# A change to a kernel

A Trainium2 kernel in Tile for eight cores. Each change is traced through the code before it is run; then its result is given, and at the end why.

## The inputs

From the reference program:

~~~python
kernel_name = 'mk_cond_resid_d1_seqx_r4_8c6c49'
_drawn_inputs = setup_float32
def setup_float32(seed: int=0):
    np.random.seed(seed)
    _w = jnp.asarray
    def _rec_inputs():
        import jax
        import jax.numpy as jnp
        _rk = jax.random.key(0)
        x = -0.0002928 + 1 * jax.random.normal(jax.random.fold_in(_rk, 1), (64, 64, 256), jnp.float32)
        _lenS = 64 - jax.random.randint(jax.random.fold_in(_rk, 7), (64,), 0, max(1, 64 // 4) + 1, jnp.int32)
        _lenS2 = 64 - jax.random.randint(jax.random.fold_in(_rk, 8), (64,), 0, max(1, 64 // 4) + 1, jnp.int32)
        cond_256 = -0.106481 + 1.03144 * jax.random.normal(jax.random.fold_in(_rk, 11), (64, 64), jnp.float32)
        return (x, cond_256)
    x, cond_256 = _rec_inputs()
    def _L0_cond_setup():
        import jax, jax.numpy as jnp
        import numpy as np
        TOP_K = 2
        EPS = 1e-06
        B, S, H, G, E, M = (2, 512, 256, 64, 8, 512)
        key = jax.random.key(0)
        ks = jax.random.split(key, 16)
        s_h = 1.0 / np.sqrt(H)
        s_g = 1.0 / np.sqrt(G)
        s_m = 1.0 / np.sqrt(M)
        return {'x': jax.random.normal(ks[0], (B, S, H), jnp.float32), 'genre_embed': jax.random.normal(ks[1], (B, 1, G), jnp.float32), 'rms_w': jnp.ones((H,), jnp.float32), 'wg_W': jax.random.normal(ks[2], (H, E), jnp.float32) * s_h, 'wg_b': jnp.zeros((E,), jnp.float32), 'gg_W': jax.random.normal(ks[3], (G, E), jnp.float32) * s_g, 'gg_b': jnp.zeros((E,), jnp.float32), 'W1': jax.random.normal(ks[4], (E, H, M), jnp.float32) * s_h, 'b1': jnp.zeros((E, M), jnp.float32), 'W2': jax.random.normal(ks[5], (E, M, M), jnp.float32) * s_m, 'b2': jnp.zeros((E, M), jnp.float32), 'W3': jax.random.normal(ks[6], (E, M, H), jnp.float32) * s_m, 'b3': jnp.zeros((E, H), jnp.float32)}
    _L0_cond_all = _L0_cond_setup()
    _L0_cond_in = {k: v for k, v in _L0_cond_all.items() if k in ('rms_w', 'wg_W', 'wg_b', 'gg_W', 'gg_b', 'W1', 'b1', 'W2', 'b2', 'W3', 'b3')}
    del _L0_cond_all
    return {'x': x, 'cond_256': cond_256, 'L0_cond_rms_w': _L0_cond_in['rms_w'], 'L0_cond_wg_W': _L0_cond_in['wg_W'], 'L0_cond_wg_b': _L0_cond_in['wg_b'], 'L0_cond_gg_W': _L0_cond_in['gg_W'], 'L0_cond_gg_b': _L0_cond_in['gg_b'], 'L0_cond_W1': _L0_cond_in['W1'], 'L0_cond_b1': _L0_cond_in['b1'], 'L0_cond_W2': _L0_cond_in['W2'], 'L0_cond_b2': _L0_cond_in['b2'], 'L0_cond_W3': _L0_cond_in['W3'], 'L0_cond_b3': _L0_cond_in['b3']}
def setup_float32(seed=0):
    import zlib
    import numpy as np
    out = dict(_drawn_inputs(seed))
    spreads = {'L0_cond_rms_w': (1.0, 0.2),
     'L0_cond_wg_b': (0.0, 0.1),
     'L0_cond_gg_b': (0.0, 0.1),
     'L0_cond_b1': (0.0, 0.32),
     'L0_cond_b2': (0.0, 0.1),
     'L0_cond_b3': (0.0, 0.1)}
    factors = {}
    for name, (base, spread) in spreads.items():
        noise = np.random.default_rng([zlib.crc32(name.encode()), seed]).standard_normal(out[name].shape)
        drawn = base * np.exp(spread * noise) if base else spread * noise
        out[name] = jnp.asarray(drawn.astype(out[name].dtype))
    for name, factor in factors.items():
        out[name] = (out[name] * factor).astype(out[name].dtype)
    return out
def setup_inputs():
    return {k: jnp.asarray(v).astype(jnp.bfloat16) for k, v in setup_float32(0).items()}
~~~

## The kernel

This version passes the check below.

~~~python
from contextlib import ExitStack
from concourse import mybir
from concourse.masks import make_identity
from concourse.libnrt import (
    PhysicalAddress, get_dma_mask_from_physical, logical_to_physical_core_id)
BF = mybir.dt.bfloat16
F32 = mybir.dt.float32
I32 = mybir.dt.int32
U16 = mybir.dt.uint16
ALU = mybir.AluOpType
AF = mybir.ActivationFunctionType
AX = mybir.AxisListType
E, H, M, G = 8, 256, 512, 64
TT = 4
CAP = 64
GROUPS = [list(range(8))]
NF = 4
ALL, HA, HB = (0, 4), (0, 2), (2, 4)
PARTS = (HA, HB)
GRPS = [(p, ALL) for p in range(NF // 2)] + [(p, ts) for ts in PARTS for p in range(NF // 2, E // 2)]
UNITS = [(2 * p + i, ts) for p, ts in GRPS for i in range(2)]
NU = len(UNITS)
OVF_MARK, OVF_AT = 0, 2
NW = NF + 2 * (E - NF)
RANKS = (0, 1, 4, 5, 2, 3, 6, 7)
RECV = {HA: ((0, 4), (4, 8)), HB: ((0, 2), (2, 4), (4, 8))}
def input_shard_spec():
    return {"x": (None, ("core_b", "core_a", "hbm"), None)}
def kernel(tc, ins, outs):
    nc = tc.nc
    out = outs[0]
    x = ins["x"]
    cond = ins["cond_256"]
    rms = ins["L0_cond_rms_w"]
    wgW, wgb = ins["L0_cond_wg_W"], ins["L0_cond_wg_b"]
    ggW, ggb = ins["L0_cond_gg_W"], ins["L0_cond_gg_b"]
    W1, b1 = ins["L0_cond_W1"], ins["L0_cond_b1"]
    W2, b2 = ins["L0_cond_W2"], ins["L0_cond_b2"]
    W3, b3 = ins["L0_cond_W3"], ins["L0_cond_b3"]
    with (
        tc.sbuf_pool(name="const", bufs=1) as cp,
        tc.sbuf_pool(name="work", bufs=2) as wp,
        tc.psum_pool(name="acc", bufs=1) as accp,
        tc.psum_pool(name="ps", bufs=6) as psp,
        nc.allow_non_contiguous_dma("small parameter loads"),
        ExitStack() as stack,
    ):
        ET = mybir.EngineType
        stack.enter_context(tc.manual_schedule(engines={ET.PE, ET.DVE, ET.Activation, ET.Pool}))
        x_sb = cp.tile([128, TT, H], BF, name="x_sb")
        nc.sync.dma_start(out=x_sb[:].rearrange("p t d -> p (t d)"), in_=x.rearrange("b (g t) d -> (b g) (t d)", g=2))
        ident = cp.tile([128, 128], BF, name="ident")
        make_identity(nc, ident[:])
        cond_sb = cp.tile([64, G], BF, name="cond_sb")
        gg_sb = cp.tile([G + 2, E], BF, name="gg_sb")
        wg_sb = cp.tile([128, 2, E], BF, name="wg_sb")
        rms_sb = cp.tile([128, 2], BF, name="rms_sb")
        prm = cp.tile([80, 128], BF, name="prm")
        b3_sb = cp.tile([E, H], BF, name="b3_sb")
        wrm = cp.tile([128, 2], F32, name="wrm")
        nc.vector.memset(wrm[:], 0.0)
        nc.scalar.activation(wrm[:, 1:2], wrm[:, 0:1], AF.Exp)
        w1 = [cp.tile([128, 2, M], BF, name=f"w1_{e}") for e in range(E)]
        w2 = [cp.tile([128, 4, M], BF, name=f"w2_{e}") for e in range(E)]
        w3 = [cp.tile([128, 4, H], BF, name=f"w3_{e}") for e in range(E)]
        def load_w(w, W, e):
            nc.sync.dma_start(out=w[e][:], in_=W[e].rearrange("(k p) m -> p k m", p=128))
        nc.sync.dma_start(out=wg_sb[:], in_=wgW.rearrange("(k p) e -> p k e", p=128))
        nc.gpsimd.dma_start(out=rms_sb[:], in_=rms.rearrange("(k p) -> p k", p=128))
        load_w(w1, W1, 0)
        nc.sync.dma_start(out=cond_sb[:], in_=cond[:, :])
        nc.gpsimd.dma_start(out=gg_sb[0:G, :], in_=ggW[:, :])
        nc.gpsimd.dma_start(out=gg_sb[G:G + 1, :], in_=wgb.rearrange("(o e) -> o e", o=1))
        nc.gpsimd.dma_start(out=gg_sb[G + 1:G + 2, :], in_=ggb.rearrange("(o e) -> o e", o=1))
        load_w(w1, W1, 1)
        nc.sync.dma_start(out=prm[0:32, :], in_=b1.rearrange("e (t p) -> (e t) p", p=128))
        nc.sync.dma_start(out=prm[32:64, :], in_=b2.rearrange("e (t p) -> (e t) p", p=128))
        load_w(w2, W2, 0)
        nc.sync.dma_start(out=prm[64:80, :], in_=b3.rearrange("e (t p) -> (e t) p", p=128))
        nc.gpsimd.dma_start(out=b3_sb[:], in_=b3[:, :])
        for i in range(2, E + 2):
            if i < E:
                load_w(w1, W1, i)
            load_w(w3, W3, i - 2)
            if i <= E:
                load_w(w2, W2, i - 1)
        engs = {"pe": nc.tensor, "act": nc.scalar, "dve": nc.vector}
        creg, nreg, wreg = {}, {}, {}
        def const_regs(nm):
            for v, r in creg[nm].items():
                engs[nm].reg_mov(r, v)
        for nm, eng in engs.items():
            creg[nm] = {v: eng.alloc_register(f"{nm}_c{v}") for v in (1, 128, CAP, TT, 2)}
            if nm != "pe":
                const_regs(nm)
            wreg[nm] = [eng.alloc_register(f"{nm}_w{i}") for i in range(4)]
            nreg[nm] = eng.alloc_register(f"{nm}_n")
        wid = cp.tile([1, 12], F32, name="wid")
        widc = cp.tile([1, 12], F32, name="widc")
        nc.gpsimd.memset(wid[:], 1.0)
        ones = cp.tile([128, 128], BF, name="ones")
        nc.vector.memset(ones[:], 1.0)
        mhalf = cp.tile([128, TT], F32, name="mhalf")
        nc.vector.memset(mhalf[:], -0.5)
        cT = cp.tile([G + 2, 64, 2], BF, name="cT")
        nc.vector.memset(cT[G:G + 2], 1.0)
        yT = []
        for i in range(2):
            yT.append([])
            for hh in range(2):
                t = cp.tile([128, TT, 128], BF, name=f"yT{i}{hh}")
                nc.vector.memset(t[:], 0.0)
                yT[i].append(t)
        tri = cp.tile([128, 128], BF, name="tri")
        nc.gpsimd.affine_select(
            out=tri[:], in_=ones[:], compare_op=ALU.is_gt, fill=0.0, base=0,
            pattern=[[1, 128]], channel_multiplier=-1,
        )
        io_i = cp.tile([128, CAP], I32, name="io_i")
        nc.gpsimd.iota(io_i[:], pattern=[[1, CAP]], base=1, channel_multiplier=0)
        def warm(n):
            wt = psp.tile([128, 512], F32, name="wt", tag="ps")
            for i in range(n):
                nc.tensor.matmul(wt[:, 0:128], lhsT=ident[:], rhs=ident[:], start=True, stop=True)
        acc = [accp.tile([128, 2, H], F32, name=f"acc{i}") for i in range(2)]
        def resid(b):
            nc.tensor.matmul(acc[b][:], lhsT=ident[:], rhs=x_sb[:, b:4:2, :],
                             start=True, stop=False, skip_group_check=True)
        ss = cp.tile([128, TT], F32, name="ss")
        junk = [cp.tile([128, H], F32, name=f"junk{t}") for t in range(TT)]
        def square_act(t):
            nc.scalar.activation(junk[t][:], x_sb[:, t, :], AF.Square, accum_out=ss[:, t:t + 1])
        def square_dve(t):
            nc.vector.scalar_tensor_tensor(
                junk[t][:], x_sb[:, t, :], 1.0, x_sb[:, t, :], op0=ALU.mult, op1=ALU.mult, accum_out=ss[:, t:t + 1])
        cT_ps = psp.tile([64, 64], BF, name="cT_ps", tag="ps")
        xT_ps = [psp.tile([128, 2, 128], BF, name=f"xT_ps{t}", tag="ps") for t in range(TT)]
        xT = [cp.tile([128, 2, 128], BF, name=f"xT{t}") for t in range(TT)]
        order = (0, 1, 3, 2)
        for t in order:
            for k in range(2):
                nc.tensor.transpose(xT_ps[t][:, k, :], x_sb[:, t, k * 128:(k + 1) * 128], ident[:])
        nc.tensor.transpose(cT_ps[:], cond_sb[:], ident[0:64, 0:64])
        wf = cp.tile([128, 2, E], F32, name="wf")
        whl = cp.tile([128, 2, 2, E], BF, name="whl")
        rstd = cp.tile([128, TT], F32, name="rstd")
        ms = cp.tile([128, TT], F32, name="ms")
        square_act(0)
        square_act(2)
        square_dve(1)
        square_dve(3)
        nc.vector.tensor_scalar(ms[:], ss[:], 1e-6 * H, None, op0=ALU.add)
        nc.gpsimd.tensor_tensor(rstd[:], ms[:], mhalf[:], op=ALU.pow)
        nc.scalar.copy(xT[0][:], xT_ps[0][:])
        nc.vector.tensor_copy(xT[1][:], xT_ps[1][:])
        nc.scalar.copy(xT[3][:], xT_ps[3][:])
        nc.vector.tensor_tensor(wf[:], wg_sb[:], rms_sb[:].unsqueeze(2).to_broadcast([128, 2, E]), op=ALU.mult)
        nc.vector.tensor_copy(xT[2][:], xT_ps[2][:])
        nc.vector.tensor_copy(whl[:, :, 0, :], wf[:])
        nc.vector.tensor_tensor(whl[:, :, 1, :], wf[:], whl[:, :, 0, :], op=ALU.subtract)
        nc.vector.tensor_copy(cT[0:G], cT_ps[:].unsqueeze(2).to_broadcast([64, 64, 2]))
        io64 = cp.tile([128, CAP], BF, name="io64")
        nc.vector.tensor_copy(io64[:], io_i[:])
        io8 = cp.tile([128, E], F32, name="io8")
        nc.vector.tensor_scalar(io8[:], io_i[:, 0:E], -1.0, None, op0=ALU.add)
        lg_ps = psp.tile([128, TT, E], F32, name="lg_ps", tag="ps")
        for t in order:
            for i, (hl, k) in enumerate(((0, 0), (0, 1), (1, 0), (1, 1))):
                nc.tensor.matmul(lg_ps[:, t, :], lhsT=xT[t][:, k, :], rhs=whl[:, k, hl, :],
                                 start=(i == 0), stop=(i == 3))
        gl_ps = psp.tile([128, E], F32, name="gl_ps", tag="ps")
        nc.tensor.matmul(gl_ps[:], lhsT=cT[:].rearrange("g a b -> g (a b)"), rhs=gg_sb[:], start=True, stop=True)
        gl = cp.tile([128, E], F32, name="gl")
        nc.scalar.copy(gl[:], gl_ps[:])
        resid(0)
        resid(1)
        warm(8)
        lgs = cp.tile([128, TT, E], F32, name="lgs")
        logit = cp.tile([128, TT, E], F32, name="logit")
        m8 = cp.tile([128, TT, 8], F32, name="m8")
        idx = cp.tile([128, TT, 8], U16, name="idx")
        nc.vector.scalar_tensor_tensor(lgs[:], lg_ps[:], H ** 0.5, rstd[:].unsqueeze(2).to_broadcast([128, TT, E]),
                                       op0=ALU.mult, op1=ALU.mult)
        nc.vector.tensor_tensor(logit[:], lgs[:], gl[:].unsqueeze(1).to_broadcast([128, TT, E]), op=ALU.add)
        for t in range(TT):
            nc.vector.max(m8[:, t, :], logit[:, t, :])
        for t in range(TT):
            nc.vector.max_index(idx[:, t, :], m8[:, t, :], logit[:, t, :])
        dl = cp.tile([128, TT, E], F32, name="dl")
        nc.gpsimd.tensor_tensor(dl[:], logit[:], m8[:, :, 0:1].to_broadcast([128, TT, E]), op=ALU.subtract)
        ex = cp.tile([128, TT, E], F32, name="ex")
        nc.scalar.activation(ex[:], dl[:], AF.Exp)
        eq = cp.tile([128, 2, TT, E], BF, name="eq")
        nc.vector.tensor_tensor(
            eq[:], idx[:, :, 0:2].rearrange("p t j -> p j t").unsqueeze(3).to_broadcast([128, 2, TT, E]),
            io8[:].unsqueeze(1).unsqueeze(1).to_broadcast([128, 2, TT, E]), op=ALU.is_equal)
        mask = cp.tile([128, TT, E], BF, name="mask")
        nc.vector.tensor_tensor(mask[:], eq[:, 0], eq[:, 1], op=ALU.add)
        const_regs("pe")
        cum_ps = psp.tile([128, TT * E], F32, name="cum_ps", tag="ps")
        cnt_ps = psp.tile([1, TT, E], F32, name="cnt_ps", tag="ps")
        for j in range(2):
            nc.tensor.matmul(cnt_ps[:].rearrange("p t e -> p (t e)"), lhsT=ones[:, 0:1],
                             rhs=eq[:, j].rearrange("p t e -> p (t e)"), start=(j == 0), stop=(j == 1))
        for j in range(2):
            nc.tensor.matmul(cum_ps[:], lhsT=tri[:], rhs=eq[:, j].rearrange("p t e -> p (t e)"),
                             start=(j == 0), stop=(j == 1))
        prm_ps = psp.tile([128, 80], BF, name="prm_ps", tag="ps")
        nc.tensor.transpose(prm_ps[:], prm[:], ident[0:80, 0:80])
        warm(7)
        mflat = mask[:].rearrange("p t e -> p (t e)")
        valm = cp.tile([128, TT, E], BF, name="valm")
        words = [cp.tile([1, 4], F32, name="words0"), cp.tile([1, 4], I32, name="words1")]
        nc.vector.tensor_reduce(wid[:, 0:NF], cnt_ps[:].rearrange("p t e -> p e t")[:, 0:NF, :], axis=AX.X, op=ALU.max)
        nc.vector.tensor_reduce(wid[:, NF:NW].rearrange("p (h e) -> p h e", h=2),
                                cnt_ps[:].rearrange("p (h t) e -> p h e t", h=2)[:, :, NF:E, :], axis=AX.X, op=ALU.max)
        nc.vector.scalar_tensor_tensor(
            valm[:].rearrange("p t e -> p (t e)"), cum_ps[:], 1.0, mflat, op0=ALU.add, op1=ALU.mult)
        most = cp.tile([1, 1], I32, name="most")
        nc.vector.tensor_reduce(most[:], wid[:], axis=AX.X, op=ALU.max)
        nc.vector.tensor_scalar(widc[:], wid[:], float(CAP), 1.0, op0=ALU.min, op1=ALU.max)
        def build_P(P, p, t0, t1):
            n = t1 - t0
            nc.vector.tensor_tensor(
                P[:, t0:t1], valm[:, t0:t1, 2 * p:2 * p + 2].unsqueeze(3).to_broadcast([128, n, 2, CAP]),
                io64[:].unsqueeze(1).unsqueeze(1).to_broadcast([128, n, 2, CAP]), op=ALU.is_equal)
        def build_Pw(p, P):
            Pw = wp.tile([128, TT, 2, CAP], BF, name="Pw")
            nc.gpsimd.tensor_tensor(
                Pw[:], P[:], cw[:, :, 2 * p:2 * p + 2].unsqueeze(3).to_broadcast([128, TT, 2, CAP]), op=ALU.mult)
            return Pw
        P0 = wp.tile([128, TT, 2, CAP], BF, name="P")
        def build_P0(e, t0, t1):
            n = t1 - t0
            nc.vector.tensor_tensor(
                P0[:, t0:t1, e, :], valm[:, t0:t1, e:e + 1].to_broadcast([128, n, CAP]),
                io64[:].unsqueeze(1).to_broadcast([128, n, CAP]), op=ALU.is_equal)
        build_P0(0, 0, TT)
        nc.vector.scalar_tensor_tensor(words[0][:], widc[:, 4:8], 256.0, widc[:, 0:4], op0=ALU.mult, op1=ALU.add)
        build_P0(1, 0, 2)
        nc.vector.scalar_tensor_tensor(words[1][:], widc[:, 8:12], 65536.0, words[0][:], op0=ALU.mult, op1=ALU.add)
        build_P0(1, 2, TT)
        xg0 = [wp.tile([128, TT, 128], BF, name=f"xg{k}_4") for k in range(2)]
        bias = cp.tile([128, 80], F32, name="bias")
        nc.scalar.copy(bias[:], prm_ps[:])
        for e in range(2):
            for k in range(2):
                d_ps = psp.tile([128, TT, CAP], F32, name="d_ps0", tag="ps")
                for t in range(TT):
                    nc.tensor.matmul(d_ps[:, t, :], lhsT=x_sb[:, t, k * 128:(k + 1) * 128],
                                     rhs=P0[:, t, e, :], start=True, stop=True)
                (nc.scalar.copy if k == 0 else nc.vector.tensor_copy)(xg0[k][:, :, e * CAP:(e + 1) * CAP], d_ps[:])
        warm(3)
        P1 = wp.tile([128, TT, 2, CAP], BF, name="P")
        build_P(P1, 1, 0, 2)
        def load_widths():
            for nm, eng in engs.items():
                eng.reg_load(wreg[nm], words[1][0:1, 0:4])
        def shapes(nm, eng, u):
            return eng.shape_register(2 * (u % 8)), eng.shape_register(2 * (u % 8) + 1)
        def set_width(u):
            t0, t1 = UNITS[u][1]
            for nm, eng in engs.items():
                c = creg[nm]
                nv = nreg[nm]
                w = UNITS[u][0] + (E - NF if t0 == 2 else 0)
                eng.reg_alu(nv, wreg[nm][w % 4], 8 * (w // 4), ALU.logical_shift_right)
                eng.reg_alu(nv, nv, 255, ALU.bitwise_and)
                eng.move_shape(list(shapes(nm, eng, u)),
                               [[(c[1], nv), (c[128], c[t1 - t0]), (c[1], c[1]), (c[1], c[1])],
                                [(c[1], nv), (c[CAP], c[t1 - t0]), (c[1], c[1]), (c[1], c[1])]])
        def evac(on_act, o, osh, i, bcol, u, relu):
            eng = nc.scalar if on_act else nc.vector
            sh = shapes(None, eng, u)
            o, i = o.shape_from_register(sh[osh]), i.shape_from_register(sh[1])
            if on_act:
                nc.scalar.activation(o, i, AF.Relu if relu else AF.Identity, bias=bcol)
            elif relu:
                nc.vector.tensor_scalar(o, i, bcol, 0.0, op0=ALU.add, op1=ALU.max)
            else:
                nc.vector.tensor_scalar(o, i, bcol, None, op0=ALU.add)
        xgs, Pws, h1s, h2s, PTs, yss = {}, {}, {}, {}, {}, {}
        def sel(p, half):
            if half == 0:
                P = wp.tile([128, TT, 2, CAP], BF, name="P")
                build_P(P, p, 0, 2)
                Pws[p] = P
            else:
                P = Pws[p]
                build_P(P, p, 2, 4)
                Pws[p] = (P, build_Pw(p, P))
        def disp(p, ts):
            P = Pws[p][0]
            n = ts[1] - ts[0]
            xg = []
            for k in range(2):
                d_ps = psp.tile([128, n, 128], F32, name="d_ps", tag="ps")
                for t in range(*ts):
                    nc.tensor.matmul(d_ps[:, t - ts[0], :], lhsT=x_sb[:, t, k * 128:(k + 1) * 128],
                                     rhs=P[:, t, :, :].rearrange("p e c -> p (e c)"), start=True, stop=True)
                g = wp.tile([128, n, 128], BF, name=f"xg{k}_{n}")
                (nc.vector.tensor_copy if k == 0 else nc.scalar.copy)(g[:], d_ps[:])
                xg.append(g[:])
            for q, sub in GRPS:
                if q == p and ts[0] <= sub[0] and sub[1] <= ts[1]:
                    xgs[q, sub] = [g[:, sub[0] - ts[0]:sub[1] - ts[0], :] for g in xg]
        def l1(u):
            e, ts = UNITS[u]
            n, sh = ts[1] - ts[0], shapes(None, nc.tensor, u)
            xg, e2 = xgs[e // 2, ts], e % 2
            h1s[u] = []
            for mt in range(4):
                hp = psp.tile([128, n, CAP], F32, name="hp", tag="ps")
                for k in range(2):
                    nc.tensor.matmul(hp[:].shape_from_register(sh[1]), lhsT=w1[e][:, k, mt * 128:(mt + 1) * 128],
                                     rhs=xg[k][:, :, e2 * CAP:(e2 + 1) * CAP].shape_from_register(sh[0]),
                                     start=(k == 0), stop=(k == 1))
                h1 = wp.tile([128, n, CAP], BF, name=f"h1_{mt}_{n}")
                evac(mt % 2 == 0 or (mt == 1 and u < 2), h1[:], 1, hp[:], bias[:, e * 4 + mt:e * 4 + mt + 1], u, True)
                h1s[u].append(h1)
        def l2(u):
            e, ts = UNITS[u]
            n, sh = ts[1] - ts[0], shapes(None, nc.tensor, u)
            h1 = h1s[u]
            h2s[u] = []
            for mt in range(4):
                hp = psp.tile([128, n, CAP], F32, name="hp", tag="ps")
                for k in range(4):
                    nc.tensor.matmul(hp[:].shape_from_register(sh[1]), lhsT=w2[e][:, k, mt * 128:(mt + 1) * 128],
                                     rhs=h1[k][:].shape_from_register(sh[1]), start=(k == 0), stop=(k == 3))
                h2 = wp.tile([128, n, CAP], BF, name=f"h2_{mt}_{n}")
                evac(mt % 2 == 0, h2[:], 1, hp[:], bias[:, 32 + e * 4 + mt:32 + e * 4 + mt + 1], u, True)
                h2s[u].append(h2)
        def l3(u):
            e, ts = UNITS[u]
            n, sh = ts[1] - ts[0], shapes(None, nc.tensor, u)
            h2, p, e2 = h2s[u], e // 2, e % 2
            for hh in range(2):
                yp = psp.tile([128, n, CAP], F32, name="hp", tag="ps")
                for k in range(4):
                    nc.tensor.matmul(yp[:].shape_from_register(sh[1]), lhsT=w3[e][:, k, hh * 128:(hh + 1) * 128],
                                     rhs=h2[k][:].shape_from_register(sh[1]), start=(k == 0), stop=(k == 3))
                evac(hh == 0, yT[p % 2][hh][:, ts[0]:ts[1], e2 * CAP:(e2 + 1) * CAP], 0, yp[:],
                     bias[:, 64 + e * 2 + hh:64 + e * 2 + hh + 1], u, False)
        def pwt(p, ts):
            Pw = Pws[p][1]
            n = ts[1] - ts[0]
            pt_ps = psp.tile([128, n, 128], BF, name="pt_ps", tag="ps")
            for t in range(*ts):
                nc.tensor.transpose(pt_ps[:, t - ts[0], :], Pw[:, t].rearrange("p e c -> p (e c)"), ident[:])
            PT = wp.tile([128, n, 128], BF, name=f"PT{n}")
            nc.scalar.copy(PT[:], pt_ps[:])
            PTs[p, ts] = PT
        def yst(p, ts):
            n = ts[1] - ts[0]
            ys = []
            for i in range(2):
                ws = [(t, hh) for t in range(n) for hh in range(2)][i * n:(i + 1) * n]
                ys_ps = psp.tile([128, n * 128], BF, name="ys_ps", tag="ps")
                for j, (t, hh) in enumerate(ws):
                    nc.tensor.transpose(ys_ps[:, j * 128:(j + 1) * 128], yT[p % 2][hh][:, ts[0] + t, :], ident[:])
                y = wp.tile([128, n * 128], BF, name=f"ys{i}_{n}")
                (nc.vector.tensor_copy if i == 0 else nc.scalar.copy)(y[:], ys_ps[:])
                ys.append(y)
            yss[p, ts] = ys
        def comb(p, ts):
            n = ts[1] - ts[0]
            w = min(n * 128, H)
            for j in range(n * H // w):
                t, c = ts[0] + j * w // H, j * w % H
                y = yss[p, ts][j * w // (n * 128)]
                nc.tensor.matmul(acc[t % 2][:, t // 2, c:c + w], lhsT=PTs[p, ts][:, t - ts[0], :],
                                 rhs=y[:, j * w % (n * 128):j * w % (n * 128) + w],
                                 start=False, stop=(p == NP - 1), skip_group_check=True)
        def overflow():
            cwo = cp.tile([128, TT, E], F32, name="cwo")
            nc.vector.scalar_tensor_tensor(cwo[:], valm[:], float(CAP), cw[:], op0=ALU.is_gt, op1=ALU.mult)
            cwob = cp.tile([128, TT, E], BF, name="cwob")
            nc.vector.tensor_copy(cwob[:], cwo[:])
            ct_ps = psp.tile([E, TT, 128], BF, name="ct_ps", tag="ps")
            for t in range(TT):
                nc.tensor.transpose(ct_ps[:, t, :], cwob[:, t, :], ident[:])
            ct = cp.tile([E, TT, 128], BF, name="ct")
            nc.vector.tensor_copy(ct[:], ct_ps[:])
            def add(t, lhsT, rhs):
                nc.tensor.matmul(acc[t % 2][:, t // 2, :], lhsT=lhsT, rhs=rhs, start=False, stop=False,
                                 skip_group_check=True)
            def relu(h, hp, bcol, mt):
                if mt % 2:
                    nc.vector.tensor_scalar(h[:], hp[:], bcol, 0.0, op0=ALU.add, op1=ALU.max)
                else:
                    nc.scalar.activation(h[:], hp[:], AF.Relu, bias=bcol)
            for t in range(TT):
                add(t, ct[:, t, :], b3_sb[:])
            for e in range(E):
                ho = [[], []]
                for mt in range(4):
                    hp = psp.tile([128, TT, 128], F32, name="ohp", tag="ps")
                    for t in range(TT):
                        for k in range(2):
                            nc.tensor.matmul(hp[:, t, :], lhsT=w1[e][:, k, mt * 128:(mt + 1) * 128],
                                             rhs=xT[t][:, k, :], start=(k == 0), stop=(k == 1))
                    h = wp.tile([128, TT, 128], BF, name=f"oh1_{mt}")
                    relu(h, hp, bias[:, e * 4 + mt:e * 4 + mt + 1], mt)
                    ho[0].append(h)
                for mt in range(4):
                    hp = psp.tile([128, TT, 128], F32, name="ohp", tag="ps")
                    for k in range(4):
                        nc.tensor.matmul(hp[:], lhsT=w2[e][:, k, mt * 128:(mt + 1) * 128], rhs=ho[0][k][:],
                                         start=(k == 0), stop=(k == 3))
                    h = wp.tile([128, TT, 128], BF, name=f"oh2_{mt}")
                    relu(h, hp, bias[:, 32 + e * 4 + mt:32 + e * 4 + mt + 1], mt)
                    ho[1].append(h)
                for t in range(TT):
                    yp = psp.tile([128, H], F32, name="oyp", tag="ps")
                    for k in range(4):
                        nc.tensor.matmul(yp[:], lhsT=ho[1][k][:, t, :], rhs=w3[e][:, k, :],
                                         start=(k == 0), stop=(k == 3))
                    y = wp.tile([128, H], BF, name=f"oy{t}")
                    nc.vector.tensor_scalar(y[:], yp[:], cwo[:, t, e:e + 1], None, op0=ALU.mult)
                    add(t, ident[:], y[:])
        NP = E // 2
        every = {}
        def result(ts):
            t0, t1 = ts
            ob = every[ts][0][:, 0, :]
            for t in range(*ts):
                (nc.scalar.copy if t % 2 else nc.vector.tensor_copy)(
                    ob[:, (t - t0) * H:(t - t0 + 1) * H], acc[t % 2][:, t // 2, :])
            i = sum(len(RECV[q]) for q in PARTS[:PARTS.index(ts)])
            o = out.rearrange("b (r g t) d -> g b r t d", r=8, g=2)
            for arm in tc.SwitchCoreId([ET.Pool, ET.SP]):
                rank = arm.logical % 8
                peers = [logical_to_physical_core_id(arm.logical - rank + r, arm.node_id_4) for r in range(8)]
                masks = [get_dma_mask_from_physical(peers[r], peers[0]) for r in range(8)]
                if rank:
                    slab = RANKS.index(rank)
                    k = [slab < r1 for r0, r1 in RECV[ts]].index(True)
                    dst = PhysicalAddress.from_phys(peers[0], node_id=arm.node_id_4)
                    cc.remote_dma(every[ts][k][:, slab - RECV[ts][k][0], :], ob, remote_sem=cc.sems[i + k],
                                  pid=dst.pnc, routing_id=dst.rid, dma_engine_mask=masks[rank])
                    continue
                if i == 0:
                    cc.wait_entry_barrier(synchronizes=[])
                for k, (r0, r1) in enumerate(RECV[ts]):
                    ev = every[ts][k]
                    cc.wait_inc(cc.sems[i + k], sum(bin(m).count("1") for m in [masks[r] for r in RANKS[max(r0, 1):r1]]),
                                acquire=[shared(ts, k)])
                    for g in range(2):
                        (nc.gpsimd if ts == HB and k < 2 else nc.sync).dma_start(out=o[g][:, r0:r1, t0:t1, :].rearrange("b r t d -> b r (t d)"),
                                          in_=ev[:].rearrange("(b g) r f -> g b r f", g=2)[g])
        def shared(ts, k):
            return every[ts][k][:, 1:, :] if k == 0 else every[ts][k][:]
        for ts in PARTS:
            every[ts] = [cp.tile([128, r1 - r0, (ts[1] - ts[0]) * H], BF, name=f"every{ts[0]}_{r0}")
                         for r0, r1 in RECV[ts]]
        def group(u):
            return GRPS[u // 2]
        if True:
            cmax = nc.values_load(most[0:1, 0:1], engines=(ET.PE, ET.DVE, ET.Activation), min_val=0, max_val=128,
                                  skip_runtime_bounds_check_because="a count among 128 tokens")
            load_widths()
            xgs[group(0)] = [xg0[0][:], xg0[1][:]]
            cc = stack.enter_context(tc.collective(
                replica_groups=GROUPS, shared_outs=[shared(ts, k) for ts in PARTS for k in range(len(RECV[ts]))],
                sems=sum(len(r) for r in RECV.values())))
            set_width(0)
            l1(0)
            build_P(P1, 1, 2, 4)
            sm = cp.tile([128, TT], F32, name="sm")
            nc.vector.tensor_reduce(sm[:], ex[:], axis=AX.X, op=ALU.add)
            rs = cp.tile([128, TT], F32, name="rs")
            nc.vector.reciprocal(rs[:], sm[:])
            cwu = cp.tile([128, TT, E], F32, name="cwu")
            nc.gpsimd.tensor_tensor(cwu[:], ex[:], mask[:], op=ALU.mult)
            cw = cp.tile([128, TT, E], BF, name="cw")
            nc.gpsimd.tensor_tensor(cw[:], cwu[:], rs[:].unsqueeze(2).to_broadcast([128, TT, E]), op=ALU.mult)
            Pws[0] = (P0, build_Pw(0, P0))
            Pws[1] = (P1, build_Pw(1, P1))
            set_width(1)
            sel_at = {}
            for p in range(2, NP):
                sel_at[2 * p - 5] = [(p, 0)]
                sel_at[2 * p - 4] = [(p, 1)]
            for u in range(-1, NU):
                if u + 2 < NU and u:
                    l1(u + 2)
                if u + 3 < NU:
                    if (u + 3) % 2 == 0 and u > 0:
                        p, ts = group(u + 3)
                        if (p, ts) not in xgs:
                            disp(p, ts if ts == ALL or ts == HA else HB)
                    set_width(u + 3)
                if u > 0 and u % 2 == 0:
                    yst(*group(u - 1))
                if u >= 0:
                    l3(u)
                if u == 0:
                    l1(u + 2)
                if u >= 0 and u % 2 == 0:
                    pwt(*group(u))
                fin = u > 0 and u % 2 == 0 and group(u - 1)[0] == NP - 1
                if fin:
                    comb(*group(u - 1))
                    result(group(u - 1)[1])
                if u + 1 < NU:
                    l2(u + 1)
                if u == -1:
                    disp(*group(2))
                if u == OVF_MARK:
                    tc.mark_branch_hint_location("overflow", engines=(ET.PE,))
                if u == OVF_AT:
                    with tc.If(cmax > CAP, preferred_fallthrough_block=True, label="overflow"):
                        overflow()
                for a in sel_at.get(u, ()):
                    sel(*a)
                if u > 0 and u % 2 == 0 and not fin:
                    comb(*group(u - 1))
            yst(*group(NU - 1))
            comb(*group(NU - 1))
        result(PARTS[-1])
~~~

## The check

Each version is built for the chip and then run in the instruction-level simulator with its race detector on. The run must end, and the outputs must be finite and agree with the reference within bounds. A version can fail by a data race, a semaphore race, a deadlock, NaN or inf, wrong values, a read of memory that it has not written, or a refusal by the build. The simulator fills memory that was never written with NaN and refuses most reads of bytes that still belong to an earlier tile. Tile gives a tile its slot at its first write; tiles of one tag take their slots in the order in which the code first writes them, while other ready work may be reordered; a deadlock over slots is found when the kernel is built.

## Change 1, to the kernel above

~~~diff
--- before.py
+++ after.py
@@ -20,7 +20,7 @@
 GRPS = [(p, ALL) for p in range(NF // 2)] + [(p, ts) for ts in PARTS for p in range(NF // 2, E // 2)]
 UNITS = [(2 * p + i, ts) for p, ts in GRPS for i in range(2)]
 NU = len(UNITS)
-OVF_MARK, OVF_AT = 0, 2
+OVF_AT = 7
 NW = NF + 2 * (E - NF)
 RANKS = (0, 1, 4, 5, 2, 3, 6, 7)
 RECV = {HA: ((0, 4), (4, 8)), HB: ((0, 2), (2, 4), (4, 8))}
@@ -40,6 +40,8 @@
     with (
         tc.sbuf_pool(name="const", bufs=1) as cp,
         tc.sbuf_pool(name="work", bufs=2) as wp,
+        tc.sbuf_pool(name="work2", bufs=2) as wp2,
+        tc.sbuf_pool(name="work3", bufs=2) as wp3,
         tc.psum_pool(name="acc", bufs=1) as accp,
         tc.psum_pool(name="ps", bufs=6) as psp,
         nc.allow_non_contiguous_dma("small parameter loads"),
@@ -279,10 +281,11 @@
                 nc.vector.tensor_scalar(o, i, bcol, 0.0, op0=ALU.add, op1=ALU.max)
             else:
                 nc.vector.tensor_scalar(o, i, bcol, None, op0=ALU.add)
+        pools = [wp]
         xgs, Pws, h1s, h2s, PTs, yss = {}, {}, {}, {}, {}, {}
         def sel(p, half):
             if half == 0:
-                P = wp.tile([128, TT, 2, CAP], BF, name="P")
+                P = pools[0].tile([128, TT, 2, CAP], BF, name="P")
                 build_P(P, p, 0, 2)
                 Pws[p] = P
             else:
@@ -298,7 +301,7 @@
                 for t in range(*ts):
                     nc.tensor.matmul(d_ps[:, t - ts[0], :], lhsT=x_sb[:, t, k * 128:(k + 1) * 128],
                                      rhs=P[:, t, :, :].rearrange("p e c -> p (e c)"), start=True, stop=True)
-                g = wp.tile([128, n, 128], BF, name=f"xg{k}_{n}")
+                g = pools[0].tile([128, n, 128], BF, name=f"xg{k}_{n}")
                 (nc.vector.tensor_copy if k == 0 else nc.scalar.copy)(g[:], d_ps[:])
                 xg.append(g[:])
             for q, sub in GRPS:
@@ -315,7 +318,7 @@
                     nc.tensor.matmul(hp[:].shape_from_register(sh[1]), lhsT=w1[e][:, k, mt * 128:(mt + 1) * 128],
                                      rhs=xg[k][:, :, e2 * CAP:(e2 + 1) * CAP].shape_from_register(sh[0]),
                                      start=(k == 0), stop=(k == 1))
-                h1 = wp.tile([128, n, CAP], BF, name=f"h1_{mt}_{n}")
+                h1 = pools[0].tile([128, n, CAP], BF, name=f"h1_{mt}_{n}")
                 evac(mt % 2 == 0 or (mt == 1 and u < 2), h1[:], 1, hp[:], bias[:, e * 4 + mt:e * 4 + mt + 1], u, True)
                 h1s[u].append(h1)
         def l2(u):
@@ -328,7 +331,7 @@
                 for k in range(4):
                     nc.tensor.matmul(hp[:].shape_from_register(sh[1]), lhsT=w2[e][:, k, mt * 128:(mt + 1) * 128],
                                      rhs=h1[k][:].shape_from_register(sh[1]), start=(k == 0), stop=(k == 3))
-                h2 = wp.tile([128, n, CAP], BF, name=f"h2_{mt}_{n}")
+                h2 = pools[0].tile([128, n, CAP], BF, name=f"h2_{mt}_{n}")
                 evac(mt % 2 == 0, h2[:], 1, hp[:], bias[:, 32 + e * 4 + mt:32 + e * 4 + mt + 1], u, True)
                 h2s[u].append(h2)
         def l3(u):
@@ -348,7 +351,7 @@
             pt_ps = psp.tile([128, n, 128], BF, name="pt_ps", tag="ps")
             for t in range(*ts):
                 nc.tensor.transpose(pt_ps[:, t - ts[0], :], Pw[:, t].rearrange("p e c -> p (e c)"), ident[:])
-            PT = wp.tile([128, n, 128], BF, name=f"PT{n}")
+            PT = pools[0].tile([128, n, 128], BF, name=f"PT{n}")
             nc.scalar.copy(PT[:], pt_ps[:])
             PTs[p, ts] = PT
         def yst(p, ts):
@@ -359,7 +362,7 @@
                 ys_ps = psp.tile([128, n * 128], BF, name="ys_ps", tag="ps")
                 for j, (t, hh) in enumerate(ws):
                     nc.tensor.transpose(ys_ps[:, j * 128:(j + 1) * 128], yT[p % 2][hh][:, ts[0] + t, :], ident[:])
-                y = wp.tile([128, n * 128], BF, name=f"ys{i}_{n}")
+                y = pools[0].tile([128, n * 128], BF, name=f"ys{i}_{n}")
                 (nc.vector.tensor_copy if i == 0 else nc.scalar.copy)(y[:], ys_ps[:])
                 ys.append(y)
             yss[p, ts] = ys
@@ -400,7 +403,7 @@
                         for k in range(2):
                             nc.tensor.matmul(hp[:, t, :], lhsT=w1[e][:, k, mt * 128:(mt + 1) * 128],
                                              rhs=xT[t][:, k, :], start=(k == 0), stop=(k == 1))
-                    h = wp.tile([128, TT, 128], BF, name=f"oh1_{mt}")
+                    h = pools[0].tile([128, TT, 128], BF, name=f"oh1_{mt}")
                     relu(h, hp, bias[:, e * 4 + mt:e * 4 + mt + 1], mt)
                     ho[0].append(h)
                 for mt in range(4):
@@ -408,7 +411,7 @@
                     for k in range(4):
                         nc.tensor.matmul(hp[:], lhsT=w2[e][:, k, mt * 128:(mt + 1) * 128], rhs=ho[0][k][:],
                                          start=(k == 0), stop=(k == 3))
-                    h = wp.tile([128, TT, 128], BF, name=f"oh2_{mt}")
+                    h = pools[0].tile([128, TT, 128], BF, name=f"oh2_{mt}")
                     relu(h, hp, bias[:, 32 + e * 4 + mt:32 + e * 4 + mt + 1], mt)
                     ho[1].append(h)
                 for t in range(TT):
@@ -416,7 +419,7 @@
                     for k in range(4):
                         nc.tensor.matmul(yp[:], lhsT=ho[1][k][:, t, :], rhs=w3[e][:, k, :],
                                          start=(k == 0), stop=(k == 3))
-                    y = wp.tile([128, H], BF, name=f"oy{t}")
+                    y = pools[0].tile([128, H], BF, name=f"oy{t}")
                     nc.vector.tensor_scalar(y[:], yp[:], cwo[:, t, e:e + 1], None, op0=ALU.mult)
                     add(t, ident[:], y[:])
         NP = E // 2
@@ -457,7 +460,7 @@
         def group(u):
             return GRPS[u // 2]
         if True:
-            cmax = nc.values_load(most[0:1, 0:1], engines=(ET.PE, ET.DVE, ET.Activation), min_val=0, max_val=128,
+            cmax = nc.values_load(most[0:1, 0:1], engines=(ET.PE, ET.DVE, ET.Activation, ET.Pool, ET.SP), min_val=0, max_val=128,
                                   skip_runtime_bounds_check_because="a count among 128 tokens")
             load_widths()
             xgs[group(0)] = [xg0[0][:], xg0[1][:]]
@@ -482,7 +485,7 @@
             for p in range(2, NP):
                 sel_at[2 * p - 5] = [(p, 0)]
                 sel_at[2 * p - 4] = [(p, 1)]
-            for u in range(-1, NU):
+            def step(u):
                 if u + 2 < NU and u:
                     l1(u + 2)
                 if u + 3 < NU:
@@ -507,15 +510,26 @@
                     l2(u + 1)
                 if u == -1:
                     disp(*group(2))
-                if u == OVF_MARK:
-                    tc.mark_branch_hint_location("overflow", engines=(ET.PE,))
-                if u == OVF_AT:
-                    with tc.If(cmax > CAP, preferred_fallthrough_block=True, label="overflow"):
-                        overflow()
                 for a in sel_at.get(u, ()):
                     sel(*a)
                 if u > 0 and u % 2 == 0 and not fin:
                     comb(*group(u - 1))
-            yst(*group(NU - 1))
-            comb(*group(NU - 1))
-        result(PARTS[-1])
+            def tail():
+                for u in range(OVF_AT + 1, NU):
+                    step(u)
+                yst(*group(NU - 1))
+                comb(*group(NU - 1))
+                result(PARTS[-1])
+            for u in range(-1, OVF_AT + 1):
+                step(u)
+            state = [dict(d) for d in (xgs, Pws, h1s, h2s, PTs, yss)]
+            with tc.If(cmax > CAP, preferred_fallthrough_block=False) as most_if:
+                pools[0] = wp2
+                overflow()
+                tail()
+            pools[0] = wp3
+            for d, old in zip((xgs, Pws, h1s, h2s, PTs, yss), state):
+                d.clear()
+                d.update(old)
+            with most_if.Else():
+                tail()
~~~

### Trace

1. The diff, hunk by hunk.
 - `OVF_AT = 7` replaces 2, and `OVF_MARK` goes.
 - Two SBUF pools are added, `wp2` and `wp3`, two buffers per tag.
 - `pools = [wp]` becomes the source of P in `sel`, xg, h1, h2, PT, ys and the three overflow tags. `build_Pw`, P0, P1 and xg0 stay on `wp`.
 - `cmax` is loaded on Pool and SP as well.
 - The loop body becomes `step(u)`. The hint and the If leave it.
 - `tail()` holds steps 8 to 11, the last yst and comb, and both calls of `result`. It is emitted twice, under If (after `overflow()`, pool `wp2`) and under Else (pool `wp3`), with six dicts restored between.

2. Unit numbering. With NF=4, GRPS is (0,ALL),(1,ALL),(2,HA),(3,HA),(2,HB),(3,HB), so NU=12. Steps -1 to 7 run once before the branch, and `range(OVF_AT + 1, NU)` gives 8, 9, 10, 11. Every step occurs exactly once on either path.

3. Are all names from removed lines gone? `OVF_MARK` was used only in the removed hint. `step` uses `NP`, `group`, `sel_at` and `result`, all bound before the first call. `most_if` comes from the `as` clause. Nothing is left undefined.

4. First trips. Step -1: `u + 2 = 1`, l1(1), set_width(2), l2(0), `disp(*group(2))` with group(2)=GRPS[1]=(1,ALL), then sel(2,0). Step 0: set_width(3), l3(0), l1(2), pwt(0,ALL), l2(1), sel(2,1). `pools[0]` is `wp` here, so tags and slot order match the earlier version. The old If stood at step 2 between l2(3) and sel(3,1); its absence takes away only work that closed on itself.

5. Middle trip, step 7: l1(9), then `(u + 3) % 2 == 0` selects group(10)=(3,HB), whose disp writes `xg0_2` and `xg1_2`. Those tags were written at u=1, 3, 5 and 7. The fourth needs the slot of (3,HA), last read by l1(7) at u=5, so it is free. Then set_width(10), l3(7), l2(8). No sel or comb belongs to step 7, so moving the If from before those lines to after the step changes nothing there.

6. What crosses the branch? Into the tail go h1s[9], h2s[8], xg of (3,HB), PT of (3,HA) from pwt at u=6, Pw of 2 and 3, yT, acc and the shape registers. Could a PSUM tile of tag `ps` cross too, be held by Else's readers and starve If? Each hp, d_ps, pt_ps and ys_ps is evacuated inside the function that makes it, and step 7 ends in l2(8), whose four hp tiles are evacuated by `evac`. None of the six slots is held.

7. Could an SBUF slot be held by a tile that is read only later, in Else, while an If tile waits for it? h1s[9] in `wp` is read by l2(9) in both arms, so its release follows Else. A new `h1_0_2` from `wp` inside If could then stall. The tail's new tiles come from `pools[0]`, which is `wp2` in If and `wp3` in Else, so neither arm asks `wp` for a slot. Pw is the only tile function still on `wp`, and build_Pw runs for p=3 at u=2 at the latest.

8. Rotation inside an arm. h1: units 10 (u=8) and 11 (u=9), two slots. h2: units 9, 10, 11; unit 11 is written at u=10 after l3(9) at u=9 freed the first. PT2: (2,HB) at u=8 and (3,HB) at u=10. ys: (3,HA) at u=8, (2,HB) at u=10, (3,HB) at the end; the third takes the slot freed by comb(3,HA) in step 8. Overflow uses oh1, oh2 and oy, two slots each over eight experts, with readers in order. No cycle appears.

9. Does the dict restore serve Else the right tiles? `dict(d)` is shallow, so a list appended in place would leak. `l1` sets `h1s[u] = []` for u=10, 11 and `l2` sets `h2s[u] = []` for 9, 10, 11, all fresh keys. Lists for 8 and 9 are only read. Else therefore rebuilds its own h1s[10] and the rest from `wp3`, and no arm reads a tile that the other arm alone writes.

10. Accumulation. `resid` starts acc[0] and acc[1] over whole banks. Combs before the branch are (0,ALL) at u=2, (1,ALL) at u=4, (2,HA) at u=6. The first comb with `stop=True` is (3,HA) at u=8, in the tail, after `overflow()`. So overflow's `start=False` additions land before `result(HA)` copies t=0,1. The PSUM page of the Trainium skill says a matmul without the first flag adds where the bit is set; resid set all of them. A reader of acc under `result(HA)` and later HB combs share banks as before, ordered by Tile.

11. Shape registers. Tail step 8 does set_width(11) into index 2·(11%8)=6 and 7, last used by unit 3. Units 8, 9, 10 were set at u=5, 6, 7 before the branch. l1(11) at u=9 follows set_width(11) in each arm. The width source, `wreg`, is loaded once before. All good.

12. Engines in the branch. The tail now holds Pool remote DMAs and SP and Pool output DMAs. `cmax` carries ET.Pool and ET.SP, so both can take the branch. `most` is written by DVE long before, and the load precedes nothing that DVE waits for, so no cycle arises through it. SP's earlier weight loads have no wait on the tail.

13. Collective calls are now emitted twice. `cc.wait_entry_barrier` and `cc.wait_inc(cc.sems[i + k], ...)` stand in both arms, with the same sem indices. On the machine each core runs one arm: a sender increments sems[i+k] once, whichever arm it took, and rank 0 waits for the same sum in either. Cores may take different arms and still match, since `every` and the indices do not depend on the arm. Whether the builder accepts a barrier wait in two exclusive arms, or counts wait_inc cumulatively across them, lies in lines not printed; the Trainium skill does not say. `result` already places these calls in exclusive SwitchCoreId arms.

14. Else placement. Between the arms stand only Python dict operations and `pools[0] = wp3`; no instruction is issued, so Else directly follows its If.

15. Space. Weights take 64 KiB per partition, `every` 16 KiB, x, yT and junk about 10 KiB. The work pools add some tens of KiB. The sum stays far below 208 KiB. PSUM is still 2+6 banks.

16. Weighing. The printed lines show no fault. The riskiest new access is a tail tile taken while Else still holds pre-branch tiles, closed by `pools[0] = wp2` and `pools[0] = wp3`. The remaining doubt is the doubled collective waits of step 13. A pass is forecast, with a builder refusal or a hang over those waits as the likeliest alternatives.

Verdict before the run: it passes the check (chance of passing: 73 in 100).

### Result

The version passed the check.

## Why change 1 passed

A near version deadlocked:

~~~text
concourse.bass_interp.DeadlockException: Deadlock detected!
Tile h1_0_2_3034 (needed by I-3035, InstActivation from kernel.py::277) is waiting for a slot of tag 'h1_0_2' (without tag= or offset=, a tile's tag is its name) of pool 'work' (bufs=2); all of that tag's slots are held by h1_0_2_1122, h1_0_2_2049.
Tile h1_1_2_3039 (needed by I-3040, InstTensorScalarPtr from kernel.py::279) is waiting for a slot of tag 'h1_1_2' (without tag= or offset=, a tile's tag is its name) of pool 'work' (bufs=2); all of that tag's slots are held by h1_1_2_1127, h1_1_2_2054.
[cut]
~~~

From that version to this one (the hunks that bear on the fault; 7 others are left out):

~~~diff
--- before.py
+++ after.py
@@ -41,4 +41,6 @@
         tc.sbuf_pool(name="const", bufs=1) as cp,
         tc.sbuf_pool(name="work", bufs=2) as wp,
+        tc.sbuf_pool(name="work2", bufs=2) as wp2,
+        tc.sbuf_pool(name="work3", bufs=2) as wp3,
         tc.psum_pool(name="acc", bufs=1) as accp,
         tc.psum_pool(name="ps", bufs=6) as psp,
@@ -280,8 +282,9 @@
             else:
                 nc.vector.tensor_scalar(o, i, bcol, None, op0=ALU.add)
+        pools = [wp]
         xgs, Pws, h1s, h2s, PTs, yss = {}, {}, {}, {}, {}, {}
         def sel(p, half):
             if half == 0:
-                P = wp.tile([128, TT, 2, CAP], BF, name="P")
+                P = pools[0].tile([128, TT, 2, CAP], BF, name="P")
                 build_P(P, p, 0, 2)
                 Pws[p] = P
@@ -316,5 +319,5 @@
                                      rhs=xg[k][:, :, e2 * CAP:(e2 + 1) * CAP].shape_from_register(sh[0]),
                                      start=(k == 0), stop=(k == 1))
-                h1 = wp.tile([128, n, CAP], BF, name=f"h1_{mt}_{n}")
+                h1 = pools[0].tile([128, n, CAP], BF, name=f"h1_{mt}_{n}")
                 evac(mt % 2 == 0 or (mt == 1 and u < 2), h1[:], 1, hp[:], bias[:, e * 4 + mt:e * 4 + mt + 1], u, True)
                 h1s[u].append(h1)
@@ -522,6 +525,8 @@
             state = [dict(d) for d in (xgs, Pws, h1s, h2s, PTs, yss)]
             with tc.If(cmax > CAP, preferred_fallthrough_block=False) as most_if:
+                pools[0] = wp2
                 overflow()
                 tail()
+            pools[0] = wp3
             for d, old in zip((xgs, Pws, h1s, h2s, PTs, yss), state):
                 d.clear()
~~~

The weak place is `h1s[9]`. It is written before the branch by `l1(9)` at step 7 into tags such as `h1_0_2` of `work`, and `l2(9)` reads it at step 8 in both arms. Its slot is therefore released only after Else's read.

Inside an arm, `l1(10)` takes the slot that unit 8 left, and `l1(11)` at step 9 needs another before `l2(10)` has freed unit 10. With one pool there is none.

The near version's message shows this: `h1_0_2_3034` and `h1_1_2_3039` wait while both slots of their tag in `work` (bufs=2) are held by `h1_0_2_1122`, `h1_0_2_2049` and their `h1_1_2` counterparts. Likely 1122 is unit 9, 2049 is If's unit 10 and 3034 is If's unit 11; the message names neither units nor arms.

Here `h1 = pools[0].tile(...)`, with `pools[0] = wp2` in If and `pools[0] = wp3` before Else, gives each arm two fresh slots per tag. Units 10 and 11 fit, and no arm waits for `work`. The rule that a tile keeps its slot until all readers are done, those in a later arm included, rests on Tile's release depending on all accessors and agrees with the message. The deadlock was found while building, so the near version gave no program.

The trace in hindsight. The forecast was right. Step 7 decided it: `h1s[9]` in `wp` is read in both arms, "its release follows Else", and `pools[0]` keeps each arm off `wp`. The near version's run bears that out, and step 8's count of two h1 units per arm completes it. Recounted, step 12 gives one false reason, that the load "precedes nothing that DVE waits for". On Pool the load comes before `cwu`, `cw` and `build_Pw`, and DVE waits for `build_Pw`, because `sel(2, 0)` writes a third tile of tag `P` into a slot that `build_Pw` must have read first. Its conclusion holds, since DVE writes `most` before any of these. Step 1's "three overflow tags" are three tile lines with twelve tags, four each of `oh1_{mt}`, `oh2_{mt}` and `oy{t}`. Step 13 rested on left-out builder lines and said so. The pass settles that the doubled collective calls were accepted; `cc.wait_inc` only announces a count, and a dependent in an arm waits for that arm's own count. Behaviour on a chip is not run.

To carry over: when code is duplicated into If and Else, list each tile written before the branch and read in an arm, and count the slots its tag has left inside each arm; that tile's slot comes back only after the whole If and Else.
